# A change to a kernel

A Trainium2 kernel in raw Bass. Each change is traced through the code before it is run; then its result is given, and at the end why.

## The inputs

From the reference program:

~~~python
kernel_name = 'mk_xattn_ffn_d1_seqx_r4_1576ee'
_drawn_inputs = setup_inputs
def setup_inputs(seed: int=0):
    np.random.seed(seed)
    _w = jnp.asarray
    def _rec_inputs():
        import jax
        import jax.numpy as jnp
        _rk = jax.random.key(seed)
        x = 7.22e-05 + 1 * jax.random.normal(jax.random.fold_in(_rk, 1), (32, 128, 512), jnp.float32)
        _lenS = 128 - jax.random.randint(jax.random.fold_in(_rk, 7), (32,), 0, max(1, 128 // 4) + 1, jnp.int32)
        _lenS2 = 128 - jax.random.randint(jax.random.fold_in(_rk, 8), (32,), 0, max(1, 128 // 4) + 1, jnp.int32)
        _ctx_2048P = jax.random.normal(jax.random.fold_in(_rk, 11), (32, 16, 512), jnp.float32)
        _ctx_2048c = jax.random.dirichlet(jax.random.fold_in(_rk, 511), 0.3 * jnp.ones((16,), jnp.float32), (32, 128))
        _ctx_2048t = jnp.einsum('bsk,bkd->bsd', _ctx_2048c, _ctx_2048P)
        _ctx_2048t = _ctx_2048t * jax.lax.rsqrt(jnp.mean(jnp.square(_ctx_2048t)) + 1e-12) * 0.953939
        ctx_2048 = 4.13588e-05 + 0.999923 * (_ctx_2048t + 0.3 * jax.random.normal(jax.random.fold_in(_rk, 611), (32, 128, 512), jnp.float32))
        return (x, ctx_2048)
    x, ctx_2048 = _rec_inputs()
    def _L0_xattn_setup():
        import jax, jax.numpy as jnp
        import numpy as np
        N_HEAD = 8
        key = jax.random.key(seed)
        k1, k2, k3 = jax.random.split(key, 3)
        b, d, m = (4, 256, 512)
        c, n = (256, 512)
        q = jax.random.normal(k1, (b, d, m), dtype=jnp.float32)
        k = jax.random.normal(k2, (d // d * b, d, n), dtype=jnp.float32).reshape(b, d, n)
        v = jax.random.normal(k3, (b, c, n), dtype=jnp.float32)
        return {'q': q, 'k': k, 'v': v}
    _L0_xattn_all = _L0_xattn_setup()
    _L0_xattn_in = {k: v for k, v in _L0_xattn_all.items() if k in ()}
    del _L0_xattn_all
    def _L0_ffn_setup():
        import jax, jax.numpy as jnp
        import numpy as np
        DIM = 512
        HIDDEN = 2048
        NUM_EXPERTS = 2
        BATCH, SEQ = (4, 256)
        key = jax.random.key(seed)
        k1, k2, k3, k4 = jax.random.split(key, 4)
        x = jax.random.normal(k1, (BATCH, SEQ, DIM), dtype=jnp.float32)
        w_router = jax.random.normal(k2, (NUM_EXPERTS, DIM), dtype=jnp.float32) * (1.0 / np.sqrt(DIM))
        w_fc = jax.random.normal(k3, (NUM_EXPERTS, HIDDEN, DIM), dtype=jnp.float32) * (1.0 / np.sqrt(DIM))
        w_proj = jax.random.normal(k4, (NUM_EXPERTS, DIM, HIDDEN), dtype=jnp.float32) * (1.0 / np.sqrt(HIDDEN))
        return {'x': x, 'w_router': w_router, 'w_fc': w_fc, 'w_proj': w_proj}
    _L0_ffn_all = _L0_ffn_setup()
    _L0_ffn_in = {k: v for k, v in _L0_ffn_all.items() if k in ('w_router', 'w_fc', 'w_proj')}
    del _L0_ffn_all
    return {'x': x, 'ctx_2048': ctx_2048, 'L0_ffn_w_router': _L0_ffn_in['w_router'], 'L0_ffn_w_fc': _L0_ffn_in['w_fc'], 'L0_ffn_w_proj': _L0_ffn_in['w_proj']}
def setup_inputs(seed=0):
    import zlib
    import numpy as np
    out = dict(_drawn_inputs(seed))
    spreads = {}
    factors = {}
    for name, (base, spread) in spreads.items():
        noise = np.random.default_rng([zlib.crc32(name.encode()), seed]).standard_normal(out[name].shape)
        drawn = base * np.exp(spread * noise) if base else spread * noise
        out[name] = jnp.asarray(drawn.astype(out[name].dtype))
    for name, factor in factors.items():
        out[name] = (out[name] * factor).astype(out[name].dtype)
    return out
~~~

## The kernel

This version passes the check below. Parts that the changes do not touch are left out, as marked.

~~~python
from contextlib import ExitStack
import concourse.bass as bass
from concourse import mybir
ALU = mybir.AluOpType
ACT = mybir.ActivationFunctionType
AX = mybir.AxisListType
F32 = mybir.dt.float32
BF16 = mybir.dt.bfloat16
I32 = mybir.dt.int32
F32R = mybir.dt.float32r
P = 128
def wait(eng, sem, value):
    if not isinstance(value, int) or value > 0:
        eng.wait_ge(sem, value)
def build_program(nc, x, ctx, w_router, w_fc, w_proj, out):
    NB, D, M = x.shape
    H = 8
    DH = D // H
    NCH = M // P
    GH = 4
    NG = H // GH
    NQ = NG * NCH
    NE, HID, _ = w_fc.shape
    NTOK = NB * D
    CAP = NTOK + P
    NT = CAP // P
    KC = M // P
    HH = HID // 2
    HS = HH // 512
    HC = HH // P
    HI, LO = 0, 1
    ROW = M + 4
    LEAD = 4
    SPLIT = 6
    KR = SPLIT * DH
    EPS = 1e-5
    SCALE = 1.0 / float(DH) ** 0.5
    RING = 3
    K_PART = [0, 1, 0, 1, 2, 0]
    Q_PART = [0, 0, 1, 1, 0, 2]
    assert D == P and M == 512 and NQ == H and NB == NE * HID // P
    sorted_rows = nc.dram_tensor("sorted_rows", (CAP, ROW), F32, kind="Internal").ap()
    partial = nc.dram_tensor("partial", (CAP, M), F32, kind="Internal").ap()
    up_t = nc.dram_tensor("up_t", (2, P, NE, 2, KC, HH), F32, kind="Internal").ap()
    down_t = nc.dram_tensor("down_t", (2, P, NE, 2, HC, M), F32, kind="Internal").ap()
# ... lines 46 to 49 left out
    def wfc_block(n):
        return wfc_rows[(n // 8) % 2 * (HID // P) + n // 16 * HC + n % 8]
    def wpr_block(n):
        return wpr_rows[n // 4, :, bass.ds((n % 4) * 512, 512)]
    with ExitStack() as outer:
        def sem(name):
            return outer.enter_context(nc.semaphore(name))
        def psum(name, shape):
            return outer.enter_context(nc.psum_tensor(name, shape, F32))
        def keep(name, shape, dt):
            return outer.enter_context(nc.sbuf_tensor(name, shape, dt))
# ... lines 61 to 67 left out
        expert_of = keep("expert_of", [1, NT], I32)
        up_sb = keep("up_sb", [P, NE, 2, KC, HH], F32R)
        inner = ExitStack()
        def sb(name, shape, dt):
            return inner.enter_context(nc.sbuf_tensor(name, shape, dt))
# ... lines 73 to 116 left out
        wst = [sb("wst0", [P, 512], F32), sb("wst1", [P, 512], F32)]
        w_raw = [sb("w_raw0", [P, NCH, P], F32), sb("w_raw1", [P, NCH, P], F32)]
        w_hi = [sb("w_hi0", [P, NCH, P], F32R), sb("w_hi1", [P, NCH, P], F32R)]
        w_lo = [sb("w_lo0", [P, NCH, P], F32R), sb("w_lo1", [P, NCH, P], F32R)]
        inner.close()
        second = outer.enter_context(ExitStack())
        def sb2(name, shape, dt):
            return second.enter_context(nc.sbuf_tensor(name, shape, dt))
        down_sb = sb2("down_sb", [P, NE, 2, HC, M], F32R)
        part_in = sb2("part_in", [P, 2, M], F32)
        rows_in = sb2("rows_in", [P, 2, ROW], F32)
        f_ln = sb2("f_ln", [P, M], F32)
        f_lnt = sb2("f_lnt", [P, 2, KC, P], F32R)
        half_h = sb2("half_h", [P, 2, 512], F32)
        leaky = sb2("leaky", [P, 2, 512], F32)
        act = sb2("act", [P, 2, 512], F32)
        act_t = sb2("act_t", [P, 2, HC, P], F32R)
        absd = sb2("absd", [P, 1], F32)
        negd = sb2("negd", [P, 1], F32)
        expd = sb2("expd", [P, 1], F32)
        den = sb2("den", [P, 1], F32)
        top_w = sb2("top_w", [P, 1], F32)
        y_out = sb2("y_out", [P, M], F32)
        y_token = sb2("y_token", [P, 1], I32)
        h_bank = [s_pair[0][:, 0, :], s_pair[1][:, 0, :]]
        at_bank, y_bank, xt_bank = st_bank, o_bank, m_bank
# ... lines 143 to 177 left out
        rows_loaded, part_loaded, part_stored = sem("rows_loaded"), sem("part_loaded"), sem("part_stored")
        f_hi_done, a_hi_done = sem("f_hi_done"), sem("a_hi_done")
        f_ln_done, f_t, f_t_moved = sem("f_ln_done"), sem("f_t"), sem("f_t_moved")
        h_done, half_done, leaky_done, act_done, a_t, a_t_moved = (
            sem(n) for n in ("h_done", "half_done", "leaky_done", "act_done", "a_t", "a_t_moved"))
        negd_done, absd_done, expd_done, den_done, top_done = (
            sem(n) for n in ("negd_done", "absd_done", "expd_done", "den_done", "top_done"))
        y_psum, y_done, y_stored = sem("y_psum"), sem("y_done"), sem("y_stored")
        y_summed, count_init, passed = sem("y_summed"), sem("count_init"), sem("passed")
        scalar_left, vector_left = sem("scalar_left"), sem("vector_left")
        def has(b):
            return not isinstance(b, int) or 0 <= b < NB
        def iterations(eng, emit):
            for it in range(-3, 2):
                emit(it)
            with eng.Fori(2, NB - 4) as it:
                emit(it)
            for it in range(NB - 4, NB + 1):
                emit(it)
        def tiles(eng, emit, after_first=None):
            for p in range(2):
                emit(p * NT)
                if after_first:
                    after_first(p)
                with eng.Fori(p * NT + 1, (p + 1) * NT - p) as n:
                    emit(n)
            emit(2 * NT - 1, more=False)
        def score_head(it, s):
            return (it + 1, s + LEAD) if s < H - LEAD else (it + 2, s + LEAD - H)
        def guests(it, s):
            counts = [it + (s > 1), it + (s > 3), it + 3 + (s > 5), it - 1 + (s > 6)]
            if isinstance(it, int):
                return sum(min(max(n, 0), NB) for n in counts)
            return it * 4 + (2 + (s > 1) + (s > 3) + (s > 5) + (s > 6))
        def settled(eng):
            eng.sem_inc(passed, 1)
        block = outer.enter_context(nc.Block())
        @block.sync
        def _(sp):
            sp.dma_start(xln[:, :], w_router[0].partition_broadcast(P)).then_inc(wr_loaded, 16)
            sp.dma_start(wdiff[:, :], w_router[1].partition_broadcast(P)).then_inc(wr_loaded, 16)
            def load_inputs(b):
                wait(sp, krest_done, b)
                wait(sp, k1_done, b)
                wait(sp, v_t, b)
                sp.dma_start(c_in[:, :], ctx_dh[b]).then_inc(c_loaded, 16)
                wait(sp, q_done, b)
                sp.dma_start(x_in[:, :], x_dh[b]).then_inc(x_loaded, 16)
# ... lines 226 to 228 left out
            def step(it):
# ... lines 230 to 252 left out
                if has(it):
                    e, r = (it // 8) % 2, it % 8
                    for w, dst in (
# ... lines 256 to 259 left out
                        settled(sp)
                        sp.dma_start(dst(HI), w_hi[w][:, :, :].bitcast(F32)).then_inc(w_stored[w], 16)
                        sp.dma_start(dst(LO), w_lo[w][:, :, :].bitcast(F32)).then_inc(w_stored[w], 16)
                        if has(it + 1):
                            block_of = (wfc_block, wpr_block)[w]
# ... lines 265 to 274 left out
            def load_up(p):
                for e in range(NE):
                    for part in (HI, LO):
                        sp.dma_start(up_sb[:, e, part, :, :].bitcast(F32), up_t[p, :, e, part, :, :]).then_inc(up_loaded[e], 16)
            def load_down(p):
                for e in range(NE):
                    for part in (HI, LO):
                        sp.dma_start(down_sb[:, e, part, :, :].bitcast(F32),
                                     down_t[p, :, e, part, :, :]).then_inc(down_loaded[e], 16)
            sp.wait_ge(w_stored[0], 32 * NB)
            load_up(0)
            sp.wait_ge(scalar_left, 1)
            sp.wait_ge(vector_left, 1)
            sp.wait_ge(scattered, 16 * NB)
            sp.wait_ge(padded, 16)
            def load_rows(n):
                if not isinstance(n, int) or n >= 2:
                    sp.wait_ge(y_done, n - 1)
                    settled(sp)
                wait(sp, rows_loaded, 16 * n)
                if not isinstance(n, int):
                    settled(sp)
                sp.dma_start(rows_in[:, n % 2, :],
                             sorted_rows[bass.ds(n % NT * P, P), :]).then_inc(rows_loaded, 16)
            def store_part(n):
                sp.wait_ge(y_done, n + 1)
                settled(sp)
                sp.dma_start(partial[bass.ds(n * P, P), :], y_out[:, :]).then_inc(part_stored, 16)
            def load_part(n):
                sp.wait_ge(part_loaded, 16 * (n - NT)) if not isinstance(n, int) or n > NT else None
                if not isinstance(n, int):
                    settled(sp)
                sp.dma_start(part_in[:, n % 2, :],
                             partial[bass.ds((n - NT) * P, P), :]).then_inc(part_loaded, 16)
            load_rows(0)
            sp.wait_ge(w_stored[1], 32 * NB)
            load_down(0)
            load_rows(1)
            with sp.Fori(2, NT + 1) as n:
                load_rows(n)
                store_part(n - 2)
            sp.wait_ge(h_done, HS * NT)
            load_up(1)
            store_part(NT - 1)
            sp.wait_ge(y_psum, NT)
            load_down(1)
            sp.wait_ge(part_stored, 16 * NT)
            load_part(NT)
            load_rows(NT + 1)
            load_part(NT + 1)
            with sp.Fori(NT + 2, 2 * NT) as n:
                load_rows(n)
                load_part(n)
        @block.gpsimd
        def _(pool):
            pool.memset(ident[:, :], 0.0).then_inc(const_a, 1)
            pool.memset(upper[:, :], 1.0).then_inc(const_a, 1)
            pool.memset(ones[:, :], 1.0).then_inc(const_ready, 1)
# ... lines 333 to 338 left out
            pool.iota(ident_i[:, :], pattern=[[0, 1]], base=0, channel_multiplier=1).then_inc(const_ready, 1)
            pool.iota(starts_i[:, :], pattern=[[P, NT]], base=0, channel_multiplier=0).then_inc(const_ready, 1)
            pool.wait_ge(const_ready, 6)
            def power(dst, var, tmp, have, mid, done, b):
                pool.wait_ge(have, b + 1)
                settled(pool)
                pool.tensor_scalar(tmp[:, :], var, EPS, None, ALU.add).then_inc(mid, 1)
                pool.wait_ge(mid, b + 1)
                pool.tensor_tensor(dst, tmp[:, :], neghalf[:, :], ALU.pow).then_inc(done, 1)
            def values(b, g):
                wait(pool, pv_done, NQ * (b - 1) + NCH * (g + 1))
                pool.wait_ge(guest_read, guests(b - 3, 6))
                pool.tensor_copy(vt[:, g * GH:(g + 1) * GH, :, 0:DH],
                                 vt_next[:, b % RING, g * GH:(g + 1) * GH, :, :]).then_inc(v_half[g], 1)
            def split_weights(it, w):
                pool.wait_ge(guest_read, guests(it, 2 + 2 * w))
                wait(pool, w_stored[w], 32 * it)
                pool.tensor_tensor(w_lo[w][:, :, :], w_raw[w][:, :, :], w_hi[w][:, :, :].bitcast(F32),
                                   ALU.subtract).then_inc(w_split[w], 1)
            def step(it):
                b = it + 3
                if has(it):
                    values(it, 1)
                if has(b):
                    pool.wait_ge(k1_done, b + 1)
                    wait(pool, k2_done, b)
                    pool.tensor_tensor(krest[:, :], c_in[:, :], kparts[:, 0, :], ALU.subtract).then_inc(krest_done, 1)
                    power(rstd1[:, :], mv1[:, 1:2], ve1, mv1_done, ve1_done, rstd1_done, b)
                if has(it - 1):
# ... lines 368 to 370 left out
                if has(b):
                    pool.wait_ge(k2_done, b + 1)
                    pool.wait_ge(krest_done, b + 1)
                    pool.tensor_tensor(kparts[:, 2, :], krest[:, :], kparts[:, 1, :], ALU.subtract).then_inc(k3_done, 1)
                if has(it + 1):
                    values(it + 1, 0)
# ... lines 377 to 405 left out
        def _(sc):
            def exps(b, q):
                for hh in range(GH):
                    n = (b * NQ + q) * GH + hh
                    sc.wait_ge(shifted, n + 1)
                    if hh == 0:
                        wait(sc, pv_done, b * NQ + q - 3)
                    nc.scalar.activation(probs[:, q % 4, hh, :], st_bank[hh % 2][:, :], ACT.Exp,
                                         scale=SCALE).then_inc(exped, 1)
            def step(it):
                b = it + 3
                for s in range(NQ):
# ... lines 418 to 427 left out
                    if s == 2 and has(b):
                        sc.wait_ge(c_loaded, 16 * (b + 1))
                        wait(sc, k_stacked, 16 * SPLIT * b)
                        nc.scalar.activation(kparts[:, 0, :], c_in[:, :], ACT.Copy).then_inc(k1_done, 1)
                    if s == 3 and has(it):
                        take_weights(it, 1)
                    if s == 4 and has(b):
                        sc.wait_ge(krest_done, b + 1)
                        nc.scalar.activation(kparts[:, 1, :], krest[:, :], ACT.Copy).then_inc(k2_done, 1)
                    if s == 5 and has(b):
                        sc.wait_ge(v_t, b + 1)
                        wait(sc, v_half[1], b - RING + 1)
                        nc.scalar.activation(
                            vt_next[:, b % RING, :, :, :].rearrange("p h c d -> p c h d"),
                            st_bank[0][:, :].rearrange("p (c d h) -> p c h d", c=NCH, h=H),
                            ACT.Copy).then_inc(guest_read, 1)
                    if s == 5 and has(b):
                        sc.wait_ge(q_done, b + 1)
                        wait(sc, q_stacked, 16 * SPLIT * b)
                        nc.scalar.activation(qparts[:, 0, :], qf[:, :], ACT.Copy).then_inc(q1_done, 1)
                    if s == 6 and has(it - 1):
                        sc.wait_ge(ranked, it)
                        wait(sc, count_done, it - 1)
                        nc.scalar.activation(ranks[:, :], st_bank[0][:, 0:2], ACT.Copy).then_inc(guest_read, 1)
                    if s == 7 and has(b):
                        sc.wait_ge(qrest_done, b + 1)
                        nc.scalar.activation(qparts[:, 1, :], qrest[:, :], ACT.Copy).then_inc(q2_done, 1)
            def take_weights(it, w):
                sc.wait_ge(w_t[w], it + 1)
                wait(sc, w_split[w], it)
                wait(sc, w_stored[w], 32 * it)
                nc.scalar.activation(w_raw[w][:, :, :], st_bank[0][:, :].rearrange("p (k n) -> p k n", k=NCH),
                                     ACT.Copy)
                nc.scalar.activation(w_hi[w][:, :, :], st_bank[0][:, :].rearrange("p (k n) -> p k n", k=NCH),
                                     ACT.Copy).then_inc(guest_read, 1)
            def o_evac(b, g):
                sc.wait_ge(pv_done, NQ * b + NCH * (g + 1))
                wait(sc, o_t[g], b)
                nc.scalar.activation(o_sb[:, g, :], o_bank[:, :], ACT.Copy).then_inc(o_moved[g], 1)
            iterations(sc, step)
            nc.scalar.activation(left_mark[:, :], neghalf[:, :], ACT.Copy).then_inc(scalar_left, 1)
            sc.wait_ge(vector_left, 1)
            def round_rows(n):
                sc.wait_ge(f_t, n + 1)
                wait(sc, h_done, HS * n)
                nc.scalar.activation(f_lnt[:, HI, :, :], xt_bank[:, :].rearrange("p (k n) -> p k n", k=KC),
                                     ACT.Copy).then_inc(f_hi_done, 1)
            def tile(n, more=True):
                sc.wait_ge(absd_done, n + 1)
                nc.scalar.activation(expd[:, :], absd[:, :], ACT.Exp, scale=-1.0).then_inc(expd_done, 1)
                def turned(hs):
                    m = n * HS + hs
                    sc.wait_ge(a_t, m + 1)
                    wait(sc, y_psum, n)
                    nc.scalar.activation(act_t[:, HI, 4 * hs:4 * hs + 4, :],
                                         at_bank[hs % 2][:, :].rearrange("p (k n) -> p k n", k=4),
                                         ACT.Copy).then_inc(a_hi_done, 1)
                def slice_(hs):
                    m = n * HS + hs
                    sc.wait_ge(h_done, m + 1)
                    nc.scalar.activation(half_h[:, hs % 2, :], h_bank[hs % 2], ACT.Copy,
                                         scale=0.5).then_inc(half_done, 1)
                    sc.wait_ge(leaky_done, m + 1)
                    wait(sc, a_t, m - 1)
                    nc.scalar.activation(act[:, hs % 2, :], leaky[:, hs % 2, :], ACT.Square).then_inc(act_done, 1)
                slice_(0)
                turned(0)
                slice_(1)
                if more:
                    round_rows(n + 1)
                turned(1)
# ... lines 499 to 501 left out
        def _(pe):
            pe.wait_ge(const_ready, 6)
            pe.wait_ge(v_const, 2)
            def transposed(b, src, dst, done):
                for k in range(NCH):
                    last = nc.tensor.transpose(dst[:, k * P:(k + 1) * P], src[:, k * P:(k + 1) * P], ident[:, :])
                last.then_inc(done, 1)
            def score(b, h, j):
                n = (b * H + h) * 2 + j // 2
                if h == 0 and j == 0:
                    pe.wait_ge(k_stacked, 16 * SPLIT * (b + 1))
                    pe.wait_ge(q_stacked, 16 * SPLIT * (b + 1))
                if j % 2 == 0:
                    wait(pe, maxed, n - 1)
                last = nc.tensor.matmul(s_pair[j // 2][:, j % 2, :], qst[0:KR, b % RING, h, j * P:(j + 1) * P],
                                        kst[0:KR, b % RING, h, :], start=True, stop=True)
                if j % 2 == 1:
                    last.then_inc(scored, 1)
            def shift(it, s, b, q, hh):
                n = (b * NQ + q) * GH + hh
                h, c = (q // NCH) * GH + hh, q % NCH
                if q == 0 and hh == 0:
                    pe.wait_ge(c_stacked, 32 * (b + 1))
                wait(pe, exped, n - 1)
                if hh == 0:
                    wait(pe, guest_read, guests(it, s))
                nc.tensor.matmul(st_bank[hh % 2][:, :], kst[0:KR + 2, b % RING, h, c * P:(c + 1) * P],
                                 qst[0:KR + 2, b % RING, h, :], start=True, stop=True).then_inc(shifted, 1)
            def product(b, q):
                g, c = q // NCH, q % NCH
# ... lines 532 to 542 left out
            def guest(it, s):
# ... lines 544 to 552 left out
                if s == 6 and has(it - 1):
# ... lines 554 to 556 left out
                    nc.tensor.matmul(st_bank[0][:, 1:2], ones[:, :], to_one[:, :], start=True,
                                     stop=True).then_inc(ranked, 1)
            def bank_clear(it, s):
                n = (it * NQ + s + 1) * GH
                wait(pe, exped, made_tiles(n + 3))
                wait(pe, guest_read, guests(it, s))
            def made_tiles(n):
                return min(n, NB * NQ * GH) if isinstance(n, int) else n
            def made(n):
                return min(n, NB) if isinstance(n, int) else n
            def step(it):
                for s in range(NQ):
# ... lines 569 to 582 left out
                    if s == 2 and has(it - 1):
                        pe.wait_ge(o_normed[1], it)
                        for k in range(NCH):
                            last = nc.tensor.transpose(m_bank[:, k * P:(k + 1) * P], o_norm[:, k, :], ident[:, :])
                        last.then_inc(o_back, 1)
                    if s == 4 and has(it + 1):
                        pe.wait_ge(maxed, (it + 2) * H * 2)
                        pe.wait_ge(head_copied, it + 2)
                        wait(pe, mid_done, it)
                        nc.tensor.transpose(m_bank[0:H * NCH, 0:P], maxes[:, :], ident[:, :]).then_inc(max_t, 1)
                    if s == 6 and has(it):
                        pe.wait_ge(o_moved[0], it + 1)
# ... lines 595 to 598 left out
            pe.wait_ge(scalar_left, 1)
            pe.wait_ge(vector_left, 1)
            pe.wait_ge(table_done, 1)
            def flip(n):
                pe.wait_ge(f_ln_done, n + 1)
                wait(pe, f_t_moved, n)
                transposed(n, f_ln, xt_bank, f_t)
            PRODUCTS = ((HI, HI), (LO, HI), (HI, LO))
            def tile(n, more=True):
                first = isinstance(n, int) and n % NT == 0
                e = pe.value_load(expert_of[0:1, bass.ds(n % NT, 1)], min_val=0, max_val=NE - 1)
                def up(hs):
                    m = n * HS + hs
                    wait(pe, leaky_done, m - 1)
                    for k in range(KC):
                        for a, w in PRODUCTS:
                            last = nc.tensor.matmul(h_bank[hs % 2], f_lnt[:, a, k, :],
                                                    up_sb[:, e, w, k, hs * 512:(hs + 1) * 512],
                                                    start=(k == 0 and (a, w) == PRODUCTS[0]),
                                                    stop=(k == KC - 1 and (a, w) == PRODUCTS[-1]))
                    last.then_inc(h_done, 1)
                def turn(hs):
                    m = n * HS + hs
                    pe.wait_ge(act_done, m + 1)
                    wait(pe, a_t_moved, m - 1)
                    transposed(n, act[:, hs % 2, :], at_bank[hs % 2], a_t)
                def down(hs):
                    pe.wait_ge(a_t_moved, n * HS + hs + 1)
                    if hs == 0:
                        wait(pe, y_done, n)
                    for k in range(4 * hs, 4 * hs + 4):
                        for a, w in PRODUCTS:
                            last = nc.tensor.matmul(y_bank[:, :], act_t[:, a, k, :], down_sb[:, e, w, k, :],
                                                    start=(k == 0 and (a, w) == PRODUCTS[0]),
                                                    stop=(k == HC - 1 and (a, w) == PRODUCTS[-1]))
                    if hs == HS - 1:
                        last.then_inc(y_psum, 1)
                if first:
                    pe.wait_ge(up_loaded[0], 32 * (n // NT + 1))
                pe.wait_ge(f_t_moved, n + 1)
                up(0)
                up(1)
                turn(0)
                if more:
                    flip(n + 1)
                if first:
                    pe.wait_ge(down_loaded[0], 32 * (n // NT + 1))
                down(0)
                turn(1)
                down(1)
            def rest_loaded(p):
                pe.wait_ge(up_loaded[1], 32 * (p + 1))
                pe.wait_ge(down_loaded[1], 32 * (p + 1))
            flip(0)
            tiles(pe, tile, rest_loaded)
        @block.vector
        def _(dve):
            nc.vector.memset(kst[KR:KR + 2, :, :, :], 1.0).then_inc(v_const, 1)
            nc.vector.memset(vt[:, :, :, DH:2 * DH], 1.0).then_inc(v_const, 1)
            nc.vector.memset(count1[:, :], 0.0).then_inc(count_init, 1)
            nc.vector.memset(pad_row[:, :], 0.0).then_inc(pad_a, 1)
            dve.wait_ge(const_ready, 6)
            nc.vector.tensor_copy(token[:, :], ident_i[:, :]).then_inc(count_init, 1)
            nc.vector.tensor_copy(starts[:, :], starts_i[:, :]).then_inc(table_a, 1)
            dve.wait_ge(wr_loaded, 32)
            nc.vector.tensor_tensor(wdiff[:, :], wdiff[:, :], xln[:, :], ALU.subtract).then_inc(wdiff_ready, 1)
            dve.wait_ge(count_init, 2)
            dve.wait_ge(wdiff_ready, 1)
            def norm(b, g):
                dve.wait_ge(o_t[g], b + 1)
                got = m_bank[:, :].rearrange("p (j h r) -> p j h r", j=NCH, h=GH)
                nc.vector.reciprocal(rsum[:, :, :], got[:, :, :, DH]).then_inc(rsum_done[g], 1)
                dve.wait_ge(rsum_done[g], b + 1)
                nc.vector.tensor_tensor(
                    o_norm[:, :, g * GH * DH:(g + 1) * GH * DH].rearrange("p j (h r) -> p j h r", h=GH),
                    got[:, :, :, 0:DH], rsum[:, :, :].unsqueeze(3).to_broadcast([P, NCH, GH, DH]),
                    ALU.mult).then_inc(o_normed[g], 1)
            def maxima(b, h, pair):
                dst = max_head if h < LEAD else maxes
                dve.wait_ge(scored, (b * H + h) * 2 + pair + 1)
                nc.vector.reduce_max(dst[:, h * NCH + 2 * pair:h * NCH + 2 * pair + 2], s_pair[pair][:, :, :],
                                     AX.X).then_inc(maxed, 1)
            def step(it):
                b = it + 3
                for s in range(NQ):
# ... lines 684 to 702 left out
                    if s == 4 and has(b):
# ... lines 704 to 706 left out
                        nc.vector.tensor_scalar(qf[:, :], x_in[:, :], mv1[:, 0:1], rstd1[:, 0:1], ALU.subtract,
                                                ALU.mult).then_inc(q_done, 1)
                    if s == 5 and has(it + 1):
                        shifts(it + 1)
# ... lines 711 to 718 left out
            def middle(b):
                dve.wait_ge(o_back, b + 1)
                dve.wait_ge(res_loaded, 16 * (b + 1))
                wait(dve, scattered, 16 * b)
                nc.vector.tensor_tensor(row[:, 0:M], m_bank[:, :], x_res[:, :], ALU.add).then_inc(mid_done, 1)
                dve.wait_ge(mid_done, b + 1)
                nc.vector.bn_stats(stats2[:, :], row[:, 0:M]).then_inc(stats2_done, 1)
                dve.wait_ge(stats2_done, b + 1)
                settled(dve)
                nc.vector.bn_aggr(row[:, M:M + 2], stats2[:, :]).then_inc(mv2_done, 1)
            def route(b):
                dve.wait_ge(rstd2_done, b + 1)
                nc.vector.tensor_scalar(xln[:, :], row[:, 0:M], row[:, M:M + 1], row[:, M + 1:M + 2], ALU.subtract,
                                        ALU.mult).then_inc(xln_done, 1)
                dve.wait_ge(xln_done, b + 1)
                nc.vector.tensor_tensor_reduce(out=xln[:, :], in0=xln[:, :], in1=wdiff[:, :], scale=1.0,
                                               scalar=0.0, op0=ALU.mult, op1=ALU.add,
                                               accum_out=row[:, M + 2:M + 3]).then_inc(ldiff_done, 1)
                dve.wait_ge(ldiff_done, b + 1)
                wait(dve, ranked, b)
                nc.vector.tensor_scalar(to_one[:, :], row[:, M + 2:M + 3], 0.0, None, ALU.is_gt).then_inc(one_done, 1)
            def shifts(b):
                dve.wait_ge(max_t, b + 1)
                wait(dve, c_stacked, 32 * b)
                top = m_bank[0:H * NCH, 0:P]
                nc.vector.tensor_scalar(cparts[:, 0, :], top, -1.0, None, ALU.mult).then_inc(c1_done, 1)
                dve.wait_ge(c1_done, b + 1)
                nc.vector.scalar_tensor_tensor(out=crest[:, :], in0=top, scalar=-1.0, in1=cparts[:, 0, :],
                                               op0=ALU.mult, op1=ALU.subtract).then_inc(crest_done, 1)
                dve.wait_ge(crest_done, b + 1)
                nc.vector.tensor_copy(cparts[:, 1, :], crest[:, :]).then_inc(c2_done, 1)
            def place(b):
# ... lines 751 to 753 left out
                nc.vector.scalar_tensor_tensor(out=neg_a[:, :], in0=ranks[:, 0:1], scalar=count1[:, 0:1],
                                               in1=token[:, :], op0=ALU.add, op1=ALU.subtract).then_inc(nega_done, 1)
                nc.vector.scalar_tensor_tensor(out=neg_b[:, :], in0=token[:, :], scalar=float(CAP - 1),
                                               in1=to_one[:, :], op0=ALU.subtract, op1=ALU.mult).then_inc(negb_done, 1)
                dve.wait_ge(nega_done, b + 1)
                dve.wait_ge(negb_done, b + 1)
                nc.vector.scalar_tensor_tensor(out=slot[:, :], in0=neg_a[:, :], scalar=-1.0, in1=neg_b[:, :],
                                               op0=ALU.mult, op1=ALU.subtract).then_inc(slot_done, 1)
                nc.vector.tensor_copy(row[:, M + 3:M + 4].bitcast(I32), token[:, :]).then_inc(row_done, 1)
                nc.vector.tensor_scalar(token[:, :], token[:, :], float(P), None, ALU.add).then_inc(token_done, 1)
                nc.vector.tensor_tensor(count1[:, :], count1[:, :], ranks[:, 1:2], ALU.add).then_inc(count_done, 1)
            iterations(dve, step)
            dve.wait_ge(pad_a, 1)
            dve.wait_ge(count_done, NB)
            nc.vector.memset(pad_row[:, M + 3:M + 4].bitcast(I32), NTOK).then_inc(pad_a, 1)
            nc.vector.tensor_scalar(pad_f[:, :], count1[:, :], -1.0, float(NTOK), ALU.mult, ALU.add).then_inc(pad_a, 1)
            dve.wait_ge(pad_a, 3)
            nc.vector.tensor_tensor(pad_slot[:, :], pad_f[:, :], ident_i[:, :], ALU.add).then_inc(pad_done, 1)
            dve.wait_ge(table_a, 1)
            nc.vector.tensor_scalar(expert_of[:, :], starts[:, :], pad_f[0:1, 0:1], None, ALU.is_gt).then_inc(table_done, 1)
            dve.wait_ge(padded, 16)
            nc.vector.tensor_copy(left_mark2[:, :], neghalf[:, :]).then_inc(vector_left, 1)
            dve.wait_ge(scalar_left, 1)
            def normalise(i):
                dve.wait_ge(rows_loaded, 16 * (i + 1))
                wait(dve, f_t, i)
                nc.vector.tensor_scalar(f_ln[:, :], rows_in[:, i % 2, 0:M], rows_in[:, i % 2, M:M + 1],
                                        rows_in[:, i % 2, M + 1:M + 2], ALU.subtract,
                                        ALU.mult).then_inc(f_ln_done, 1)
                wait(dve, absd_done, i)
                nc.vector.tensor_scalar(negd[:, :], rows_in[:, i % 2, M + 2:M + 3], -1.0, None,
                                        ALU.mult).then_inc(negd_done, 1)
                dve.wait_ge(negd_done, i + 1)
                wait(dve, expd_done, i)
                nc.vector.tensor_tensor(absd[:, :], rows_in[:, i % 2, M + 2:M + 3], negd[:, :],
                                        ALU.max).then_inc(absd_done, 1)
            def take(i):
                dve.wait_ge(f_t, i + 1)
                dve.wait_ge(f_hi_done, i + 1)
                nc.vector.tensor_tensor(f_lnt[:, LO, :, :], xt_bank[:, :].rearrange("p (k n) -> p k n", k=KC),
                                        f_lnt[:, HI, :, :].bitcast(F32), ALU.subtract).then_inc(f_t_moved, 1)
            def tile(i, more, second):
                def leak(hs):
                    n = i * HS + hs
                    dve.wait_ge(half_done, n + 1)
                    wait(dve, act_done, n - 1)
                    nc.vector.tensor_tensor(leaky[:, hs % 2, :], h_bank[hs % 2], half_h[:, hs % 2, :],
                                            ALU.max).then_inc(leaky_done, 1)
                def turned(hs):
                    dve.wait_ge(a_hi_done, i * HS + hs + 1)
                    nc.vector.tensor_tensor(act_t[:, LO, 4 * hs:4 * hs + 4, :],
                                            at_bank[hs % 2][:, :].rearrange("p (k n) -> p k n", k=4),
                                            act_t[:, HI, 4 * hs:4 * hs + 4, :].bitcast(F32),
                                            ALU.subtract).then_inc(a_t_moved, 1)
                dve.wait_ge(expd_done, i + 1)
                nc.vector.tensor_scalar(den[:, :], expd[:, :], 1.0, None, ALU.add).then_inc(den_done, 1)
                dve.wait_ge(den_done, i + 1)
                nc.vector.reciprocal(top_w[:, :], den[:, :]).then_inc(top_done, 1)
                leak(0)
                turned(0)
                leak(1)
                if more:
                    normalise(i + 1)
                    take(i + 1)
                turned(1)
                dve.wait_ge(y_psum, i + 1)
                dve.wait_ge(top_done, i + 1)
                if second:
                    wait(dve, y_stored, 16 * (i - NT)) if not isinstance(i, int) or i > NT else dve.wait_ge(part_stored, 16 * NT)
                    dve.wait_ge(part_loaded, 16 * (i - NT + 1))
                    so_far = part_in[:, i % 2, :]
                else:
                    wait(dve, part_stored, 16 * i)
                    so_far = rows_in[:, i % 2, 0:M]
                nc.vector.scalar_tensor_tensor(out=y_out[:, :], in0=y_bank[:, :], scalar=top_w[:, 0:1],
                                               in1=so_far, op0=ALU.mult, op1=ALU.add).then_inc(y_summed, 1)
                nc.vector.tensor_copy(y_token[:, :], rows_in[:, i % 2, M + 3:M + 4].bitcast(I32)).then_inc(y_done, 1)
            normalise(0)
            take(0)
            second_pass = [False]
            def either(i, more=True):
                if isinstance(i, int):
                    second_pass[0] = i >= NT
                tile(i, more, second=second_pass[0])
            tiles(dve, either)
_INS = ["x", "ctx_2048", "L0_ffn_w_router", "L0_ffn_w_fc", "L0_ffn_w_proj"]
def kernel(**inputs):
    import concourse.bacc as bacc
    import numpy as np
    from concourse import mybir as _mybir
    from concourse.bass_utils import run_bass_kernel_spmd
    nc = bacc.Bacc("TRN2", target_bir_lowering=False, num_devices=1)
    arrays, args = {}, []
    for name in _INS:
        a = np.ascontiguousarray(inputs[name])
        arrays[f"in_{name}"] = a
        args.append(nc.dram_tensor(f"in_{name}", a.shape, _mybir.dt.from_np(a.dtype), kind="ExternalInput").ap())
    batches, rows, feats = inputs["x"].shape
    out = nc.dram_tensor("out", (batches * rows, feats), _mybir.dt.float32, kind="ExternalOutput").ap()
    build_program(nc, *args, out)
    r = run_bass_kernel_spmd(nc, [arrays], core_ids=[0])
    return r.results[0]["out"].reshape(batches, rows, feats)
~~~

## The check

Each version is built for the chip and then run in the instruction-level simulator with its race detector on. The run must end, and the outputs must be finite and agree with the reference within bounds. A version can fail by a data race, a semaphore race, a deadlock, NaN or inf, wrong values, a read of memory that it has not written, or a refusal by the build. The simulator fills memory that was never written with NaN and refuses most reads of bytes that still belong to an earlier tile.

## Change 1, to the kernel above

~~~diff
--- before.py
+++ after.py
@@ -123,8 +123,8 @@
         def sb2(name, shape, dt):
             return second.enter_context(nc.sbuf_tensor(name, shape, dt))
         down_sb = sb2("down_sb", [P, NE, 2, HC, M], F32R)
-        part_in = sb2("part_in", [P, 2, M], F32)
-        rows_in = sb2("rows_in", [P, 2, ROW], F32)
+        part_in = sb2("part_in", [P, 3, M], F32)
+        rows_in = sb2("rows_in", [P, 3, ROW], F32)
         f_ln = sb2("f_ln", [P, M], F32)
         f_lnt = sb2("f_lnt", [P, 2, KC, P], F32R)
         half_h = sb2("half_h", [P, 2, 512], F32)
@@ -288,13 +288,13 @@
             sp.wait_ge(scattered, 16 * NB)
             sp.wait_ge(padded, 16)
             def load_rows(n):
-                if not isinstance(n, int) or n >= 2:
-                    sp.wait_ge(y_done, n - 1)
+                if not isinstance(n, int) or n >= 3:
+                    sp.wait_ge(y_done, n - 2)
                     settled(sp)
                 wait(sp, rows_loaded, 16 * n)
                 if not isinstance(n, int):
                     settled(sp)
-                sp.dma_start(rows_in[:, n % 2, :],
+                sp.dma_start(rows_in[:, n % 3, :],
                              sorted_rows[bass.ds(n % NT * P, P), :]).then_inc(rows_loaded, 16)
             def store_part(n):
                 sp.wait_ge(y_done, n + 1)
@@ -304,23 +304,23 @@
                 sp.wait_ge(part_loaded, 16 * (n - NT)) if not isinstance(n, int) or n > NT else None
                 if not isinstance(n, int):
                     settled(sp)
-                sp.dma_start(part_in[:, n % 2, :],
+                sp.dma_start(part_in[:, n % 3, :],
                              partial[bass.ds((n - NT) * P, P), :]).then_inc(part_loaded, 16)
             load_rows(0)
             sp.wait_ge(w_stored[1], 32 * NB)
             load_down(0)
             load_rows(1)
-            with sp.Fori(2, NT + 1) as n:
+            load_rows(2)
+            with sp.Fori(3, NT + 2) as n:
                 load_rows(n)
-                store_part(n - 2)
+                store_part(n - 3)
             sp.wait_ge(h_done, HS * NT)
             load_up(1)
+            sp.wait_ge(y_psum, HS * NT)
+            load_down(1)
             store_part(NT - 1)
-            sp.wait_ge(y_psum, NT)
-            load_down(1)
             sp.wait_ge(part_stored, 16 * NT)
             load_part(NT)
-            load_rows(NT + 1)
             load_part(NT + 1)
             with sp.Fori(NT + 2, 2 * NT) as n:
                 load_rows(n)
@@ -474,11 +474,12 @@
                                      ACT.Copy).then_inc(f_hi_done, 1)
             def tile(n, more=True):
                 sc.wait_ge(absd_done, n + 1)
+                wait(sc, den_done, n)
                 nc.scalar.activation(expd[:, :], absd[:, :], ACT.Exp, scale=-1.0).then_inc(expd_done, 1)
                 def turned(hs):
                     m = n * HS + hs
                     sc.wait_ge(a_t, m + 1)
-                    wait(sc, y_psum, n)
+                    wait(sc, y_psum, m - 1)
                     nc.scalar.activation(act_t[:, HI, 4 * hs:4 * hs + 4, :],
                                          at_bank[hs % 2][:, :].rearrange("p (k n) -> p k n", k=4),
                                          ACT.Copy).then_inc(a_hi_done, 1)
@@ -605,52 +606,64 @@
                 transposed(n, f_ln, xt_bank, f_t)
             PRODUCTS = ((HI, HI), (LO, HI), (HI, LO))
             def tile(n, more=True):
-                first = isinstance(n, int) and n % NT == 0
-                e = pe.value_load(expert_of[0:1, bass.ds(n % NT, 1)], min_val=0, max_val=NE - 1)
+                expert = pe.value_load(expert_of[0:1, bass.ds(n % NT, 1)], min_val=0, max_val=NE - 1)
                 def up(hs):
                     m = n * HS + hs
                     wait(pe, leaky_done, m - 1)
                     for k in range(KC):
                         for a, w in PRODUCTS:
                             last = nc.tensor.matmul(h_bank[hs % 2], f_lnt[:, a, k, :],
-                                                    up_sb[:, e, w, k, hs * 512:(hs + 1) * 512],
+                                                    up_sb[:, expert, w, k, hs * 512:(hs + 1) * 512],
                                                     start=(k == 0 and (a, w) == PRODUCTS[0]),
                                                     stop=(k == KC - 1 and (a, w) == PRODUCTS[-1]))
                     last.then_inc(h_done, 1)
-                def turn(hs):
-                    m = n * HS + hs
-                    pe.wait_ge(act_done, m + 1)
-                    wait(pe, a_t_moved, m - 1)
-                    transposed(n, act[:, hs % 2, :], at_bank[hs % 2], a_t)
-                def down(hs):
-                    pe.wait_ge(a_t_moved, n * HS + hs + 1)
-                    if hs == 0:
-                        wait(pe, y_done, n)
-                    for k in range(4 * hs, 4 * hs + 4):
-                        for a, w in PRODUCTS:
-                            last = nc.tensor.matmul(y_bank[:, :], act_t[:, a, k, :], down_sb[:, e, w, k, :],
-                                                    start=(k == 0 and (a, w) == PRODUCTS[0]),
-                                                    stop=(k == HC - 1 and (a, w) == PRODUCTS[-1]))
-                    if hs == HS - 1:
-                        last.then_inc(y_psum, 1)
-                if first:
+                pe.wait_ge(f_t_moved, n + 1)
+                if isinstance(n, int) and n % NT == 0:
                     pe.wait_ge(up_loaded[0], 32 * (n // NT + 1))
-                pe.wait_ge(f_t_moved, n + 1)
                 up(0)
+                before = expert_before(n)
+                down(n - 1, before, 0)
+                turn(n, 0)
                 up(1)
-                turn(0)
                 if more:
                     flip(n + 1)
-                if first:
+                down(n - 1, before, 1)
+                turn(n, 1)
+            def expert_before(n):
+                if isinstance(n, int) and n == 0:
+                    return None
+                return pe.value_load(expert_of[0:1, bass.ds((n + NT - 1) % NT, 1)], min_val=0, max_val=NE - 1)
+            def turn(n, hs):
+                m = n * HS + hs
+                pe.wait_ge(act_done, m + 1)
+                wait(pe, a_t_moved, m - 1)
+                transposed(n, act[:, hs % 2, :], at_bank[hs % 2], a_t)
+            def down(n, expert, hs):
+                if isinstance(n, int) and n < 0:
+                    return
+                if isinstance(n, int) and n % NT == 0 and hs == 0:
                     pe.wait_ge(down_loaded[0], 32 * (n // NT + 1))
-                down(0)
-                turn(1)
-                down(1)
-            def rest_loaded(p):
+                pe.wait_ge(a_t_moved, n * HS + hs + 1)
+                if hs == 0:
+                    wait(pe, y_done, n)
+                for k in range(4 * hs, 4 * hs + 4):
+                    for a, w in PRODUCTS:
+                        last = nc.tensor.matmul(y_bank[:, :], act_t[:, a, k, :], down_sb[:, expert, w, k, :],
+                                                start=(k == 0 and (a, w) == PRODUCTS[0]),
+                                                stop=(k == HC - 1 and (a, w) == PRODUCTS[-1]))
+                last.then_inc(y_psum, 1)
+            flip(0)
+            for p in range(2):
+                tile(p * NT)
                 pe.wait_ge(up_loaded[1], 32 * (p + 1))
+                tile(p * NT + 1)
                 pe.wait_ge(down_loaded[1], 32 * (p + 1))
-            flip(0)
-            tiles(pe, tile, rest_loaded)
+                with pe.Fori(p * NT + 2, (p + 1) * NT - p) as n:
+                    tile(n)
+            tile(2 * NT - 1, more=False)
+            before = expert_before(2 * NT)
+            down(2 * NT - 1, before, 0)
+            down(2 * NT - 1, before, 1)
         @block.vector
         def _(dve):
             nc.vector.memset(kst[KR:KR + 2, :, :, :], 1.0).then_inc(v_const, 1)
@@ -777,65 +790,73 @@
             def normalise(i):
                 dve.wait_ge(rows_loaded, 16 * (i + 1))
                 wait(dve, f_t, i)
-                nc.vector.tensor_scalar(f_ln[:, :], rows_in[:, i % 2, 0:M], rows_in[:, i % 2, M:M + 1],
-                                        rows_in[:, i % 2, M + 1:M + 2], ALU.subtract,
+                nc.vector.tensor_scalar(f_ln[:, :], rows_in[:, i % 3, 0:M], rows_in[:, i % 3, M:M + 1],
+                                        rows_in[:, i % 3, M + 1:M + 2], ALU.subtract,
                                         ALU.mult).then_inc(f_ln_done, 1)
                 wait(dve, absd_done, i)
-                nc.vector.tensor_scalar(negd[:, :], rows_in[:, i % 2, M + 2:M + 3], -1.0, None,
+                nc.vector.tensor_scalar(negd[:, :], rows_in[:, i % 3, M + 2:M + 3], -1.0, None,
                                         ALU.mult).then_inc(negd_done, 1)
                 dve.wait_ge(negd_done, i + 1)
                 wait(dve, expd_done, i)
-                nc.vector.tensor_tensor(absd[:, :], rows_in[:, i % 2, M + 2:M + 3], negd[:, :],
+                nc.vector.tensor_tensor(absd[:, :], rows_in[:, i % 3, M + 2:M + 3], negd[:, :],
                                         ALU.max).then_inc(absd_done, 1)
             def take(i):
                 dve.wait_ge(f_t, i + 1)
                 dve.wait_ge(f_hi_done, i + 1)
                 nc.vector.tensor_tensor(f_lnt[:, LO, :, :], xt_bank[:, :].rearrange("p (k n) -> p k n", k=KC),
                                         f_lnt[:, HI, :, :].bitcast(F32), ALU.subtract).then_inc(f_t_moved, 1)
-            def tile(i, more, second):
-                def leak(hs):
-                    n = i * HS + hs
-                    dve.wait_ge(half_done, n + 1)
-                    wait(dve, act_done, n - 1)
-                    nc.vector.tensor_tensor(leaky[:, hs % 2, :], h_bank[hs % 2], half_h[:, hs % 2, :],
-                                            ALU.max).then_inc(leaky_done, 1)
-                def turned(hs):
-                    dve.wait_ge(a_hi_done, i * HS + hs + 1)
-                    nc.vector.tensor_tensor(act_t[:, LO, 4 * hs:4 * hs + 4, :],
-                                            at_bank[hs % 2][:, :].rearrange("p (k n) -> p k n", k=4),
-                                            act_t[:, HI, 4 * hs:4 * hs + 4, :].bitcast(F32),
-                                            ALU.subtract).then_inc(a_t_moved, 1)
+            def leak(i, hs):
+                n = i * HS + hs
+                dve.wait_ge(half_done, n + 1)
+                wait(dve, act_done, n - 1)
+                nc.vector.tensor_tensor(leaky[:, hs % 2, :], h_bank[hs % 2], half_h[:, hs % 2, :],
+                                        ALU.max).then_inc(leaky_done, 1)
+            def turned(i, hs):
+                dve.wait_ge(a_hi_done, i * HS + hs + 1)
+                nc.vector.tensor_tensor(act_t[:, LO, 4 * hs:4 * hs + 4, :],
+                                        at_bank[hs % 2][:, :].rearrange("p (k n) -> p k n", k=4),
+                                        act_t[:, HI, 4 * hs:4 * hs + 4, :].bitcast(F32),
+                                        ALU.subtract).then_inc(a_t_moved, 1)
+            def weigh(i):
                 dve.wait_ge(expd_done, i + 1)
                 nc.vector.tensor_scalar(den[:, :], expd[:, :], 1.0, None, ALU.add).then_inc(den_done, 1)
                 dve.wait_ge(den_done, i + 1)
                 nc.vector.reciprocal(top_w[:, :], den[:, :]).then_inc(top_done, 1)
-                leak(0)
-                turned(0)
-                leak(1)
+            def sum_up(i, second):
+                dve.wait_ge(y_psum, (i + 1) * HS)
+                dve.wait_ge(top_done, i + 1)
+                if not second or (isinstance(i, int) and i == NT):
+                    wait(dve, part_stored, 16 * i)
+                else:
+                    dve.wait_ge(y_stored, 16 * (i - NT))
+                so_far = rows_in[:, i % 3, 0:M]
+                if second:
+                    dve.wait_ge(part_loaded, 16 * (i - NT + 1))
+                    so_far = part_in[:, i % 3, :]
+                nc.vector.scalar_tensor_tensor(out=y_out[:, :], in0=y_bank[:, :], scalar=top_w[:, 0:1],
+                                               in1=so_far, op0=ALU.mult, op1=ALU.add).then_inc(y_summed, 1)
+                nc.vector.tensor_copy(y_token[:, :], rows_in[:, i % 3, M + 3:M + 4].bitcast(I32)).then_inc(y_done, 1)
+            def tile(i, second_before, more=True):
+                leak(i, 0)
                 if more:
                     normalise(i + 1)
+                turned(i, 0)
+                leak(i, 1)
+                if more:
                     take(i + 1)
-                turned(1)
-                dve.wait_ge(y_psum, i + 1)
-                dve.wait_ge(top_done, i + 1)
-                if second:
-                    wait(dve, y_stored, 16 * (i - NT)) if not isinstance(i, int) or i > NT else dve.wait_ge(part_stored, 16 * NT)
-                    dve.wait_ge(part_loaded, 16 * (i - NT + 1))
-                    so_far = part_in[:, i % 2, :]
-                else:
-                    wait(dve, part_stored, 16 * i)
-                    so_far = rows_in[:, i % 2, 0:M]
-                nc.vector.scalar_tensor_tensor(out=y_out[:, :], in0=y_bank[:, :], scalar=top_w[:, 0:1],
-                                               in1=so_far, op0=ALU.mult, op1=ALU.add).then_inc(y_summed, 1)
-                nc.vector.tensor_copy(y_token[:, :], rows_in[:, i % 2, M + 3:M + 4].bitcast(I32)).then_inc(y_done, 1)
+                if not isinstance(i, int) or i > 0:
+                    sum_up(i - 1, second_before)
+                weigh(i)
+                turned(i, 1)
             normalise(0)
             take(0)
-            second_pass = [False]
-            def either(i, more=True):
-                if isinstance(i, int):
-                    second_pass[0] = i >= NT
-                tile(i, more, second=second_pass[0])
-            tiles(dve, either)
+            for p in range(2):
+                tile(p * NT, False)
+                tile(p * NT + 1, p == 1)
+                with dve.Fori(p * NT + 2, (p + 1) * NT - p) as n:
+                    tile(n, p == 1)
+            tile(2 * NT - 1, True, more=False)
+            sum_up(2 * NT - 1, True)
 _INS = ["x", "ctx_2048", "L0_ffn_w_router", "L0_ffn_w_fc", "L0_ffn_w_proj"]
 def kernel(**inputs):
     import concourse.bacc as bacc
~~~

### Trace

1. The diff in order.
- `part_in` and `rows_in` grow from 2 to 3 slots.
- sync: `load_rows` waits `y_done` n - 2, slots become `% 3`, the loop is `Fori(3, NT + 2)`, and `load_down(1)` moves before `store_part(NT - 1)`, waiting `y_psum` HS*NT.
- scalar: a new wait on `den_done`; `turned` waits `y_psum` m - 1.
- tensor: `down` of tile n - 1 runs inside tile n; `y_psum` counts halves; `expert_before` reloads the expert; `tiles` is replaced by peeled tiles.
- vector: `weigh` and `sum_up` are split off, and `sum_up(i - 1)` runs inside tile i.

2. Constants: NB=32, NTOK=4096, CAP=4224, NT=33, HS=2, HC=8, KC=4. Growth is 2048 + 2064 = 4112 bytes per partition. The `second` set is 65536 + 65536 with `up_sb`, + 6144 + 6192 + 2048 + 4096 + 3*4096 + 8192 + 2048 and a few words, about 168 KiB. Part of `keep` is left out, so no exact total forms; the room left is about 40 KiB.

3. Row slots. Does `load_rows(n)` overwrite a live row? Slot n%3 held row n-3, whose last readers are `sum_up(n - 3)` and its `y_token` copy, which increments `y_done` to n-2. The line `sp.wait_ge(y_done, n - 2)` matches. n=3 waits 1, n=20 waits 18, n=34 waits 32. `load_rows(2)` is static and slot 2 is fresh. `rows_loaded` is waited at 16*n before each issue, so one load at a time counts. Loads cover 0, 1, 2, 3..34, then 35..65: none missing, none twice.

4. Can rows arrive too late? `normalise(i + 1)` in vector tile i needs `load_rows(i + 1)`, which needs `y_done` i-1, given by `sum_up(i - 2)` in tile i-1. This is earlier in vector order, so there is no cycle.

5. First-pass stores. Trip n stores part n-3: parts 0..31 for n=3..34, and part 32 after the loop. `sum_up(i)` rewrites `y_out` after `part_stored` 16*i. For i=32 that is 512, reached by part 31 at n=34, before sync blocks on `h_done`.

6. Pass boundary. Sync waits `h_done` 66, met by tile 32's `up(1)`. PE tile 33 waits `up_loaded[0]` 64 before its `up(0)`, so no reader of the expert 0 part of `up_sb` is active while `load_up(1)` writes that part. Then `y_psum` 66 is needed: tensor tile 33 issues `down(32, ..., 0)` and `down(32, ..., 1)`. These need `a_t_moved` 65 and 66, and `y_done` 32, all available. `flip(34)` between them needs `normalise(34)`, whose row 34 was loaded in the first loop. So 66 is reached without `load_down(1)`.

7. Does any `down` read half-replaced weights? `down(33)` sits in tile 34 and waits `down_loaded[0]` 64, since 33 % 33 = 0. Tile 33 starts at row 0 and 0 > `pad_f` is false, so its expert is 0. `down(34)` sits in tile 35, after `pe.wait_ge(down_loaded[1], 64)`. In pass 0, `down(0)` waits 32 and `down(1)` in tile 2 follows `down_loaded[1]` 32. `up(34)` follows `up_loaded[1]` 64. Closed.

8. Expert index. Tile 33 gives (33+32)%33=32, tile 35 gives 67%33=1 for tile 34, tile 65 gives 97%33=31 for tile 64, and the final call gives 98%33=32 for tile 65. All match n%NT. `expert_of` is complete, because `table_done` is waited on.

9. `act_t`. Half m overwrites half m-2, read by `down(n - 1, hs)`. With one increment per half, that `down` makes `y_psum` m-1, exactly the scalar wait. For n=1: `turned(0)` waits 1, `turned(1)` waits 2. PE issues `down(n-1,0)` before `turn(n,0)` and `down(n-1,1)` before `turn(n,1)`, so the counts arrive. The LO half follows through `a_hi_done`.

10. Accumulation in `y_bank`. `start` is set only at k=0 of half 0; between the halves PE writes `at_bank[0]`, `h_bank[1]` and `xt_bank`. The Trainium skill's PSUM page says `first_mm` clears the bits of its own 2 KiB bank. `y_bank` is `o_bank`, separate from `st_bank`, `s_pair` and `m_bank`, so half 0 survives. The next tile's half 0 waits `y_done` n, after `sum_up(n - 1)` read the bank.

11. Steady tile n by hand.
- PE: `up(0)` needs `leaky_done` 2n-1; `down(n-1,0)` needs `y_done` n-1 from `sum_up(n-2)` in vector tile n-1; `turn(n,0)` needs `act_done` 2n+1, fed by `leak(n,0)`.
- Vector: `leak(0)`, `normalise(n+1)` needs `expd_done` n+1 (first thing in scalar tile n); `turned(n,0)`; `leak(n,1)` needs `up(1)`, whose own wait is `leaky_done` 2n, behind `turn(n,0)` on PE; `take(n+1)` needs `flip(n+1)` and `round_rows(n+1)`.
- PE: `down(n-1,1)` needs `a_t_moved` 2n, from the end of vector tile n-1. Then `sum_up(n-1)` gets `y_psum` 2n.
- Scalar: `turned(1)` waits `y_psum` 2n; vector `turned(n,1)` follows.
No wait points forward.

12. Router weight. Does `weigh(i)` destroy `top_w` of i-1? `sum_up(i - 1)` is issued before it, and the `den_done` wait stands before the reciprocal. `expd` is rewritten by scalar tile n after `den_done` n, satisfied by `weigh(n-1)`, which depends on no later scalar work. `absd` is rewritten after `expd_done` i+1.

13. Second pass. `sum_up(32, False)` in tile 33 reads slot 2 of `rows_in`. `sum_up(33, True)` waits `part_stored` 528 and `part_loaded` 16. `sum_up(34)` waits `y_stored` 16, `sum_up(65)` waits 512. Part slots: 33→0, 34→1, 35→2; 36→0 follows `load_rows(36)`, which waits `y_done` 34. The pool's final loop is left out; the meaning and order of `y_done` and `y_stored` are unchanged.

14. `f_lnt` and `f_ln`. `round_rows(n+1)` waits `h_done` 2(n+1), so both `up` calls are through. `f_ln` is rewritten after `f_t` i+1. `flip(n+1)` waits `f_t_moved` n+1. Closed.

15. Address shift. Buffers after `rows_in` move up about 4112 bytes onto former `inner` bytes. Could one land on `w_hi[1]` or `w_lo[1]`, still read by DMA before `w_stored[1]` is complete? `load_rows(0)` and the first vector and scalar writes do not wait for it. The `inner` sizes are mostly left out, so this stays an unseen risk, not a finding. Other `inner` users are covered by `w_stored[0]`, `scalar_left`, `vector_left`, `scattered` and `padded`.

16. Operands: `% 3` with a loop value is the same sort of index as `b % RING`; engines and memories of each instruction are unchanged.

17. Weighing: no printed line fails. The riskiest new access is `load_down(1)` over `down_sb` while `down(32)` is deferred into tile 33; `sp.wait_ge(y_psum, HS * NT)` with half counting closes it. The shifted overlay remains the residual doubt, and would show as a race. The forecast is a pass.

Verdict before the run: it passes the check (chance of passing: 80 in 100).

### Result

The version passed the check.

## Why change 1 passed

A near version failed with a data race:

~~~text
RaceCondition: Single-core race (core 0)
WRITE(expd) without proper synchronization with prior op READ(expd) which is DVE instruction #1304, but this WRITE is only synchronized with DVE instructions through #1302.
Prior Instruction I-6979 : DVE TensorScalarPtr wait:S[expd_done]>=1 out=[dt.float32@den_set:[[1, 128], [1, 1]]] in=[dt.float32@expd_set:[[1, 128], [1, 1]], 1] op0=AluOpType.add reverse0=False op1=AluOpType.bypass reverse1=False apply_transpose=False is_tensor_scalar_addr=False is_scalar_tensor_tensor=False is_tensor_tensor_scan=False negate_second_output=False  update:S[den_done]++1
[cut]
~~~

From that version to this one:

~~~diff
--- before.py
+++ after.py
@@ -475,4 +475,5 @@
             def tile(n, more=True):
                 sc.wait_ge(absd_done, n + 1)
+                wait(sc, den_done, n)
                 nc.scalar.activation(expd[:, :], absd[:, :], ACT.Exp, scale=-1.0).then_inc(expd_done, 1)
                 def turned(hs):
~~~

The place most easily broken is `expd`. In the kernel before the change, vector tile i read `expd` into `den` first and ran `normalise(i + 1)` later. The wait `sc.wait_ge(absd_done, n + 1)` before scalar tile n's Exp therefore also covered the read by tile n - 1.

Change 1 puts `normalise(i + 1)` near the head of the vector tile and `weigh(i)` near its end. `absd_done` n + 1 can now arrive while `weigh(n - 1)` has not yet read `expd`. The added `wait(sc, den_done, n)` restores the order, because the increment sits on that reading instruction.

The near version differs by that one line. Its message names a WRITE of `expd` not ordered after DVE instruction #1304, a `TensorScalarPtr` with `S[expd_done]>=1` that updates `den_done`. That is `weigh(0)`; the write is likely scalar tile 1's Exp.

The wait cannot close a cycle. `weigh(n - 1)` needs `expd_done` n from scalar tile n - 1, and the `sum_up(n - 2)` before it needs `y_psum` 2(n - 1), which tensor tile n - 1 supplies.

The deciding rule comes from the message and the code: a write must be ordered after the previous read on another engine, for instance by a wait that this read, or a later compute instruction of its engine, satisfies.

On a chip. No chip run of this version is shown, and a pass in the simulator leaves that open.

The trace in hindsight. The deciding step is 12: "`expd` is rewritten by scalar tile n after `den_done` n", together with the remark that `weigh(n-1)` depends on no later scalar work. It does not say that moving `normalise` ahead of `weigh` made the wait necessary, and step 17 ranks `load_down(1)` as the riskier access. The recounted values agree: 4112 bytes of growth, `y_psum` 66, `part_stored` 528, expert indices 32, 1, 31 and 32. Step 15 rests on the left-out `inner` sizes; for this layout the race detector's pass settles that doubt in the simulator. Step 2 could form no exact total, and the build's acceptance settles the fit. Step 13 rests on the left-out pool loop.

To carry over. When a software-pipelining change moves a read later than an increment that used to follow it on the same engine, check each wait on that increment that also guarded reuse of the buffer read, and look for a wait on the reader's own semaphore.
